# Reworked start-up of a GNN edge kernel: DMAs split by partition count, earlier source gathers, reordered SP queue, and a shifted one-hot step

A Trainium2 kernel in raw Bass, reviewed for correctness before it was run.

## The reference

~~~python
import numpy as np
import jax
import jax.numpy as jnp
def _softmax(x, axis=-1):
    return jax.nn.softmax(x, axis=axis)
def _gelu(x):
    return jax.nn.gelu(x, approximate=True)
def _silu(x):
    return jax.nn.silu(x)
def _sigmoid(x):
    return jax.nn.sigmoid(x)
def _layernorm(x, axis=-1, eps=1e-05):
    m = jnp.mean(x, axis=axis, keepdims=True)
    v = jnp.var(x, axis=axis, keepdims=True)
    return (x - m) / jnp.sqrt(v + eps)
def _scatter_add(tgt, idx, src, axis=0):
    return tgt.at[idx].add(src)
def _segment_sum(src, seg, n):
    return jax.ops.segment_sum(src, seg, n)
kernel_name = 'mk_gnn_preln_d1_gnn_r8_3a1a56'
def setup_inputs(seed: int=0):
    np.random.seed(seed)
    _w = jnp.asarray
    def _rec_inputs():
        import jax
        import jax.numpy as jnp
        _gk = jax.random.key(seed)
        x = -0.0009044 + 1 * jax.random.normal(jax.random.fold_in(_gk, 1), (12500, 32), jnp.float32)
        src = jax.random.randint(jax.random.fold_in(_gk, 2), (400000,), 0, 12500, jnp.int32)
        dst = jax.random.randint(jax.random.fold_in(_gk, 3), (400000,), 0, 12500, jnp.int32)
        _o = jnp.argsort(dst, stable=True)
        src = src[_o]
        dst = dst[_o]
        edge_attr_32 = 0.000196303 + 1.00016 * jax.random.normal(jax.random.fold_in(_gk, 11), (400000, 32), jnp.float32)
        return (x, src, dst, edge_attr_32)
    x, src, dst, edge_attr_32 = _rec_inputs()
    def _L0_gnn_setup():
        import jax, jax.numpy as jnp
        import numpy as np
        N_NODES = 6250
        N_EDGES = 100000
        X_DIM = 32
        E_DIM = 32
        HID = 64
        OUT = 32
        key = jax.random.key(seed)
        ks = jax.random.split(key, 6)
        x = jax.random.normal(ks[0], (N_NODES, X_DIM), dtype=jnp.float32)
        edge_index = jax.random.randint(ks[1], (2, N_EDGES), 0, N_NODES, dtype=jnp.int64)
        edge_attr = jax.random.normal(ks[2], (N_EDGES, E_DIM), dtype=jnp.float32)
        in_dim = 2 * X_DIM + E_DIM
        W1 = jax.random.normal(ks[3], (in_dim, HID), dtype=jnp.float32) * (1.0 / np.sqrt(in_dim))
        b1 = jnp.zeros((HID,), dtype=jnp.float32)
        W2 = jax.random.normal(ks[4], (HID, OUT), dtype=jnp.float32) * (1.0 / np.sqrt(HID))
        b2 = jnp.zeros((OUT,), dtype=jnp.float32)
        return {'x': x, 'edge_index': edge_index, 'edge_attr': edge_attr, 'W1': W1, 'b1': b1, 'W2': W2, 'b2': b2}
    _L0_gnn_all = _L0_gnn_setup()
    _L0_gnn_in = {k: v for k, v in _L0_gnn_all.items() if k in ('W1', 'b1', 'W2', 'b2')}
    del _L0_gnn_all
    return {'x': x, 'src': src, 'dst': dst, 'edge_attr_32': edge_attr_32, 'L0_gnn_W1': _L0_gnn_in['W1'], 'L0_gnn_b1': _L0_gnn_in['b1'], 'L0_gnn_W2': _L0_gnn_in['W2'], 'L0_gnn_b2': _L0_gnn_in['b2']}
def reference(x, src, dst, edge_attr_32, L0_gnn_W1, L0_gnn_b1, L0_gnn_W2, L0_gnn_b2):
    import jax
    import jax.numpy as jnp
    def _L0_gnn_ref(x, edge_index, edge_attr, W1, b1, W2, b2):
        import jax, jax.numpy as jnp
        import numpy as np
        N_NODES = 6250
        N_EDGES = 100000
        X_DIM = 32
        E_DIM = 32
        HID = 64
        OUT = 32
        num_nodes = x.shape[0]
        rol, col = (edge_index[0], edge_index[1])
        e_feat = jnp.concatenate([x[rol], x[col], edge_attr], axis=-1)
        h = jax.nn.relu(e_feat @ W1 + b1)
        v = h @ W2 + b2
        x_cand = jax.ops.segment_max(v, col, num_segments=num_nodes)
        return jnp.maximum(x_cand, x[:, -v.shape[-1]:])
    edge_index = jnp.stack([src, dst])
    h = jnp.maximum(_layernorm(x, axis=-1), 0.0)
    x = x + _L0_gnn_ref(h, edge_index, edge_attr_32, L0_gnn_W1, L0_gnn_b1, L0_gnn_W2, L0_gnn_b2)
    return x
_drawn_inputs = setup_inputs
def setup_inputs(seed=0):
    import zlib
    import numpy as np
    out = dict(_drawn_inputs(seed))
    spreads = {'L0_gnn_b1': (0.0, 0.1), 'L0_gnn_b2': (0.0, 0.1)}
    factors = {}
    for name, (base, spread) in spreads.items():
        noise = np.random.default_rng([zlib.crc32(name.encode()), seed]).standard_normal(out[name].shape)
        drawn = base * np.exp(spread * noise) if base else spread * noise
        out[name] = jnp.asarray(drawn.astype(out[name].dtype))
    for name, factor in factors.items():
        out[name] = (out[name] * factor).astype(out[name].dtype)
    return out
~~~

## The kernel before

This version passed the check below.

Parts that the change does not touch are left out, as marked.

~~~python
import itertools
from contextlib import ExitStack
import concourse.bass as bass
from concourse import mybir
F32, BF16, I16, I32, U32 = mybir.dt.float32, mybir.dt.bfloat16, mybir.dt.int16, mybir.dt.int32, mybir.dt.uint32
ALU = mybir.AluOpType
ACT = mybir.ActivationFunctionType
AX_X = mybir.AxisListType.X
N, E, F, HID = 12500, 400000, 32, 64
EPS = 1e-5
P = 128
D = 16
BIG = 1.5e38
A = 4
LANES = P // A
R = 16
BLK = LANES * R
PAIRS = -(-E // (2 * A * BLK))
AHEAD = 7
EARLY = 3
LEN = 2 * PAIRS * BLK
assert LANES == F == 32 and A * LEN >= E and PAIRS % (2 * AHEAD) == 0
STARTS = [a * ((E - LEN) // (A - 1)) for a in range(A - 1)] + [E - LEN]
STEPS = [STARTS[a] - STARTS[a - 1] for a in range(1, A)]
assert all(0 < s < LEN for s in STEPS)
PICKS = 3
GATHERS = R - PICKS
GATHERED = GATHERS * LANES
PICKED = PICKS * LANES
WIDE = A * PICKED
PARTS = 3
FOLD = 4
FOLD_BITS = FOLD.bit_length() - 1
TILES = -(-N // (FOLD * P))
CT = 5
CHUNKS = TILES // CT
RING = 2
assert CHUNKS * CT == TILES and N % FOLD == 0 and FOLD == 1 << FOLD_BITS and FOLD * F == P and WIDE <= 512
NJ = -(-N // P)
NP = P * NJ
TAIL = N - (P - 1) * NJ
HB = 7
NHB = NJ // HB
assert HB * NHB == NJ and NHB % 2 == 0 and 0 < TAIL <= NJ
SEARCH = 640
HALF = SEARCH // 2
BP, BT = 125, 5
BLOCKS = E // SEARCH
BE = BT * SEARCH
assert BP * BT == BLOCKS and BLOCKS * SEARCH == E
ZCOL = 1000
ZDMAS = E * F // (P * ZCOL)
CLEARS_IN_FLIGHT = 3
assert ZDMAS * P * ZCOL == E * F
def wait(eng, sem, v):
    if not isinstance(v, int) or v > 0:
        eng.wait_ge(sem, v)
def build(nc, x, src, dst, edge_attr, W1, b1, W2, b2, out):
    ctx = ExitStack()
    with ctx:
        def sb(name, shape, dt=F32):
            return ctx.enter_context(nc.sbuf_tensor(name, shape, dt))
        def bank(name):
            return ctx.enter_context(nc.psum_tensor(name, [P, 512], F32))
        def sem(name):
            return ctx.enter_context(nc.semaphore(name))
        def dram(name, shape, dt=F32):
            return nc.dram_tensor(name, shape, dt, kind="Internal").ap()
# ... lines 69 to 134 left out
        ps_layers = ctx.enter_context(nc.psum_tensor("ps_layers", [P, A, 512], F32))
# ... lines 136 to 139 left out
        FB = 2 * HB
        ps_floor = [t[:, 0:FB * F].rearrange("p (j f) -> p j f", f=F) for t in (*ps_hid, *ps_rows, ps_first[0])]
        assert FB * len(ps_floor) == NJ
        ps_carry = ps_first[1][:, 0:(A - 1) * F].rearrange("p (a f) -> p a f", f=F)
        ps_b2 = ps_first[1][:, (A - 1) * F:A * F]
        x_loaded, dst_loaded = sem("x_loaded"), sem("dst_loaded")
        weights_loaded, starts_loaded, picks_read = sem("weights_loaded"), sem("starts_loaded"), sem("picks_read")
        h_written, mask_written, picks_written = sem("h_written"), sem("mask_written"), sem("picks_written")
        rows_cleared = [sem(f"rows_cleared{c}") for c in range(CLEARS_IN_FLIGHT)]
        low_row_written, start_rows_read, start_rows_written = sem("low_row_written"), sem("start_rows_read"), sem("start_rows_written")
        next_shifted = sem("next_shifted")
        zeros_made, low_made, numbers_made = sem("zeros_made"), sem("low_made"), sem("numbers_made")
        pads_made, ln_step, std_made, h_made = sem("pads_made"), sem("ln_step"), sem("std_made"), sem("h_made")
        node_ready, mask_step, rise_step = sem("node_ready"), sem("mask_step"), sem("rise_step")
        ends_ready, steps_made, searched, counted = sem("ends_ready"), sem("steps_made"), sem("searched"), sem("counted")
        first_made, place_step, scatter_staged = sem("first_made"), sem("place_step"), sem("scatter_staged")
        rows_scattered = sem("rows_scattered")
        pick_step, table_padded, table_loaded, table_step = sem("pick_step"), sem("table_padded"), sem("table_loaded"), sem("table_step")
        def by_slot(name):
            return [sem(f"{name}{s}") for s in range(2)]
        ea_loaded, first_loaded = by_slot("ea_loaded"), by_slot("first_loaded")
        ix_loaded = [sem(f"ix_loaded{s}") for s in range(AHEAD)]
        mask_loaded, picks_loaded, max_stored = by_slot("mask_loaded"), by_slot("picks_loaded"), by_slot("max_stored")
        src_gathered = [[sem(f"src_gathered{s}{g}") for g in range(2)] for s in range(AHEAD)]
        gathers_begun, loads_begun = sem("gathers_begun"), sem("loads_begun")
        ea_turned, first_turned, src_turned, dst_filled = sem("ea_turned"), sem("first_turned"), sem("src_turned"), sem("dst_filled")
        onehot_made, onehot_used, rows_masked = sem("onehot_made"), sem("onehot_used"), sem("rows_masked")
        hid_summed, hid_made, v_summed, layers_begun = sem("hid_summed"), sem("hid_made"), sem("v_summed"), sem("layers_begun")
        max_scanned, max_turned, ends_set = sem("max_scanned"), sem("max_turned"), sem("ends_set")
        carry_loaded, gather_staged, floors_begun, floor_step, floor_made = sem("carry_loaded"), sem("gather_staged"), sem("floors_begun"), sem("floor_step"), sem("floor_made")
        out_step, out_made = sem("out_step"), sem("out_made")
        max_gathered, out_written = by_slot("max_gathered"), sem("out_written")
        def chunk(a):
            return slice(a * LANES, (a + 1) * LANES)
        def row_view(t, a, start):
            return bass.AP(t.tensor, start * F, [[R * F, LANES], [2 * BLK * F, PAIRS], [BLK * F, 2], [1, R * F]])
        ea_view = [row_view(edge_attr, a, STARTS[a]) for a in range(A)]
        first_view = [row_view(first_rows, a, STARTS[a]) for a in range(A)]
        max_view = [row_view(run_max, a, a * LEN) for a in range(A)]
        ix_view = [bass.AP(src.tensor, STARTS[a], [[GATHERS, LANES], [2 * BLK, PAIRS], [BLK, 2], [1, GATHERS]]).bitcast(U32) for a in range(A)]
        mask_view = [bass.AP(mask_dram.tensor, STARTS[a], [[0, LANES], [2 * BLK, PAIRS], [1, 2 * BLK]]) for a in range(A)]
        picks_view = bass.AP(picks_dram.tensor, 0, [[0, P], [4 * WIDE, PAIRS], [1, 4 * WIDE]])
        ea_rows = rows_in[:, 0]
        first_rows_in = rows_in[:, 1]
        max_rows = rows_in[:, 2]
        mask_rows_in = mask_in[:, :, :, :].rearrange("p s g e -> p s (g e)")
        picks_in = picks[:, :, :, :, :].rearrange("p s k g w -> p s (k g w)")
        x_rows = x[0:(P - 1) * NJ, :].rearrange("(p j) f -> p j f", j=NJ)
        x_tail = x[(P - 1) * NJ:N, :].rearrange("(p j) f -> p j f", p=1)
        out_rows = out[0:(P - 1) * NJ, :].rearrange("(p j) f -> p j f", j=NJ)
        out_tail = out[(P - 1) * NJ:N, :].rearrange("(p j) f -> p j f", p=1)
        def by_rows(t, r):
            return t.rearrange("p (l r) -> p r l", r=r)
        def all_cleared(eng):
            for c in range(CLEARS_IN_FLIGHT):
                eng.wait_ge(rows_cleared[c], D * len(range(c, ZDMAS, CLEARS_IN_FLIGHT)))
        def staged(hb):
            return max(hb * HB - 1, 0), NJ if hb == NHB - 1 else (hb + 1) * HB - 1
        def all_stored(eng):
            for s in range(2):
# ... lines 200 to 202 left out
        def _(sp):
            cleared = first_rows[0:E, :].rearrange("n f -> (n f)").rearrange("(z p c) -> z p c", p=P, c=ZCOL)
            def clear(z0, z1):
                for z in range(z0, z1):
                    wait(sp, rows_cleared[z % CLEARS_IN_FLIGHT], D * (z // CLEARS_IN_FLIGHT))
                    sp.dma_start(cleared[z], zeros[:, :]).then_inc(rows_cleared[z % CLEARS_IN_FLIGHT], D)
            def load_indices(j, slot):
                for a in range(A):
                    sp.dma_start(src_ix[chunk(a), slot:slot + 1], ix_view[a][:, bass.ds(j, 1)]).then_inc(ix_loaded[slot], D)
            def load_edges(j, slot):
                for a in range(A):
                    sp.dma_start(ea_rows[chunk(a), slot:slot + 1], ea_view[a][:, bass.ds(j, 1)]).then_inc(ea_loaded[slot], D)
            def load_first(j, slot):
                for a in range(A):
                    sp.dma_start(first_rows_in[chunk(a), slot:slot + 1], first_view[a][:, bass.ds(j, 1)]).then_inc(first_loaded[slot], D)
            def load_mask(j, slot):
                for a in range(A):
                    sp.dma_start(mask_rows_in[chunk(a), slot:slot + 1], mask_view[a][:, bass.ds(j, 1)]).then_inc(mask_loaded[slot], D)
            def load_picks(j, slot):
                sp.dma_start(picks_in[:, slot:slot + 1], picks_view[:, bass.ds(j, 1)]).then_inc(picks_loaded[slot], D)
            sp.dma_start(x_sb[0:96], x_rows[0:96]).then_inc(x_loaded, D)
            sp.wait_ge(pads_made, 1)
            sp.dma_start(x_sb[96:P - 1], x_rows[96:P - 1]).then_inc(x_loaded, D)
            sp.dma_start(x_sb[P - 1:P, 0:TAIL], x_tail).then_inc(x_loaded, D)
            sp.dma_start(dst_i[:, SEARCH:SEARCH + BE], dst.rearrange("(p e) -> p e", p=BP)).then_inc(dst_loaded, D)
            sp.dma_start(dst_i[1:BP, 0:SEARCH], bass.AP(dst.tensor, BE - SEARCH, [[BE, BP - 1], [1, SEARCH]])).then_inc(dst_loaded, D)
            sp.wait_ge(zeros_made, 1)
            clear(0, 2)
            for j in range(EARLY):
                load_indices(j, j)
            sp.wait_ge(h_made, 1)
            sp.dma_start(h_dram.rearrange("(p j) f -> p j f", p=P), h_sb[:, :, :]).then_inc(h_written, D)
            clear(2, 6)
            sp.wait_ge(pick_step, 3)
            sp.dma_start(picks_dram, pick_split[:, :, :].rearrange("j k w -> j (k w)")).then_inc(picks_written, D)
            sp.wait_ge(mask_step, 3)
            sp.dma_start(mask_dram.rearrange("(p e) -> p e", p=BP), mask[:, :]).then_inc(mask_written, D)
            sp.wait_ge(h_written, D)
            sp.wait_ge(table_padded, 1)
            full = N // (FOLD * P)
            h_columns = h_dram.rearrange("(c q) f -> c (q f)", q=FOLD)
            sp.dma_start(table_f[:, 0:full, :], h_columns[0:full * P, :].rearrange("(t p) f -> p t f", p=P)).then_inc(table_loaded, D)
            sp.dma_start(table_f[0:N // FOLD - full * P, full, :], h_columns[full * P:N // FOLD, :]).then_inc(table_loaded, D)
            sp.wait_ge(first_made, 3)
            sp.dma_start(first[0:P - 1, NJ:NJ + 1], first[1:P, 0:1], allow_slow_non_contiguous=True).then_inc(next_shifted, D)
            for j in range(EARLY, AHEAD):
                load_indices(j, j)
            sp.wait_ge(picks_written, D)
            for j in range(2):
                load_picks(j, j)
            sp.wait_ge(low_made, 1)
            sp.dma_start(run_max[A * LEN:A * LEN + 1, :], low_row[:, :]).then_inc(low_row_written, D)
            clear(6, ZDMAS)
            all_cleared(sp)
            sp.wait_ge(start_rows_read, D)
            for a in range(A):
                sp.dma_start(first_rows[STARTS[a]:STARTS[a] + 1, :], start_rows[a:a + 1, :]).then_inc(start_rows_written, D)
            sp.wait_ge(mask_written, D)
            for j in range(2):
                load_mask(j, j)
            sp.wait_ge(searched, NJ)
            sp.sem_inc(loads_begun, 1)
            for j in range(2):
                load_edges(j, j)
            sp.wait_ge(rows_scattered, D * NJ)
            sp.sem_inc(loads_begun, 1)
            for j in range(2):
                load_first(j, j)
            def store(j, slot):
                sp.wait_ge(max_turned, j * 2 + 2)
                sp.sem_inc(loads_begun, 1)
                for a in range(A):
                    sp.dma_start(max_view[a][:, bass.ds(j, 1)], max_rows[chunk(a), slot:slot + 1]).then_inc(max_stored[slot], D)
            def feed(j, k, turn, loads=True, indices=True):
                slot = k % 2
                if loads:
# ... lines 279 to 287 left out
                if indices:
                    for g in range(2):
                        sp.wait_ge(src_gathered[k % AHEAD][g], turn * (2 * D * GATHERS) + (k // AHEAD + 1) * (D * GATHERS))
                        sp.sem_inc(loads_begun, 1)
                    load_indices(j + AHEAD, k % AHEAD)
# ... lines 293 to 297 left out
            TURNS = PAIRS // (2 * AHEAD)
            with sp.Fori(0, TURNS - 1) as i:
                for k in range(2 * AHEAD):
                    feed(i * (2 * AHEAD) + k, k, i)
            for k in range(2 * AHEAD):
                j = (TURNS - 1) * 2 * AHEAD + k
                feed(j, k, TURNS - 1, loads=j + 2 < PAIRS, indices=j + AHEAD < PAIRS)
            all_stored(sp)
            for a in range(1, A):
                sp.dma_start(carry[:, a - 1, :], bass.AP(run_max.tensor, ((a - 1) * LEN + STEPS[a - 1]) * F, [[0, P], [1, F]])).then_inc(carry_loaded, D)
            for hb in range(1, NHB, 2):
                sp.wait_ge(out_made, hb + 1)
                cols = slice((hb - 1) * HB, (hb + 1) * HB)
                sp.dma_start(out_rows[:, cols, :], out_sb[0:P - 1, cols, :]).then_inc(out_written, D)
                if cols.start < TAIL:
                    tail = slice(cols.start, min(cols.stop, TAIL))
                    sp.dma_start(out_tail[:, tail, :], out_sb[P - 1:P, tail, :]).then_inc(out_written, D)
            sp.wait_ge(out_written, D * (NHB // 2 + -(-TAIL // (2 * HB))))
        @block_.gpsimd
        def _(pool):
            pool.memset(zeros[:, :], 0.0).then_inc(zeros_made, 1)
            pool.iota(node_i[:, :], pattern=[[1, NJ]], base=0, channel_multiplier=NJ).then_inc(numbers_made, 1)
            pool.iota(node_row_i, pattern=[[1, HB], [NJ, P]], base=0, channel_multiplier=0).then_inc(numbers_made, 1)
            pool.iota(column_i[:, :], pattern=[[P, TILES]], base=0, channel_multiplier=1).then_inc(numbers_made, 1)
            pool.memset(low_row[:, :], -BIG).then_inc(low_made, 1)
            def gather_row(slot, g, r):
                pool.indirect_dma_start(
                    out=src_in[:, slot, g, r, :], out_offset=None, in_=h_dram[:, :],
                    in_offset=bass.IndirectOffsetOnAxis(ap=src_ix[:, slot, g, r:r + 1], axis=0),
                ).then_inc(src_gathered[slot][g], D)
            def gather_pair(slot, turn):
                pool.wait_ge(ix_loaded[slot], (A * D) * turn + A * D)
                pool.sem_inc(gathers_begun, 1)
                for g in range(2):
                    for r in range(GATHERS):
                        gather_row(slot, g, r)
            pool.wait_ge(starts_loaded, D * (2 * A - 1))
            pool.wait_ge(h_written, D)
            pool.indirect_dma_start(out=start_rows[:, :], out_offset=None, in_=h_dram[:, :],
                                    in_offset=bass.IndirectOffsetOnAxis(ap=start_ix[:, 0:1], axis=0)).then_inc(start_rows_read, D)
            for j in range(EARLY):
                gather_pair(j, 0)
            pool.wait_ge(start_rows_written, A * D)
            all_cleared(pool)
            for j in range(EARLY, AHEAD):
                pool.wait_ge(ix_loaded[j], A * D)
            between = iter([(j, g, r) for j in range(EARLY, AHEAD) for g in range(2) for r in range(GATHERS)])
            for hb in range(NHB):
                pool.wait_ge(scatter_staged, hb + 1)
                pool.sem_inc(gathers_begun, 1)
                for j in range(*staged(hb)):
                    pool.indirect_dma_start(
                        out=first_rows[:, :], out_offset=bass.IndirectOffsetOnAxis(ap=scatter_ix[:, j:j + 1], axis=0),
                        in_=h_sb[:, j, :], in_offset=None,
                    ).then_inc(rows_scattered, D)
                    for slot, g, r in itertools.islice(between, 1):
                        gather_row(slot, g, r)
            for slot, g, r in between:
                gather_row(slot, g, r)
            with pool.Fori(1, PAIRS // AHEAD) as i:
                for slot in range(AHEAD):
                    pool.wait_ge(src_turned, i * (2 * AHEAD) + (slot * 2 + 2 - 2 * AHEAD))
                    pool.sem_inc(gathers_begun, 1)
                    gather_pair(slot, i)
            all_stored(pool)
            pool.wait_ge(low_row_written, D)
            pool.wait_ge(gather_staged, 1)
            for hb in range(NHB):
                if hb >= 2:
                    pool.wait_ge(out_made, hb - 1)
                    pool.sem_inc(gathers_begun, 1)
                for k in range(HB):
                    j = hb * HB + k
                    pool.indirect_dma_start(
# ... lines 372 to 375 left out
        def _(act):
            for a in range(A):
                act.dma_start(pick_i[:, :, a, :], bass.AP(src.tensor, STARTS[a] + GATHERED, [[2 * BLK, PAIRS], [BLK, 2], [1, PICKED]])).then_inc(picks_read, D)
            for a in range(A):
                act.dma_start(start_ix[a:a + 1, :], dst[STARTS[a]:STARTS[a] + 1].rearrange("(o e) -> o e", o=1).bitcast(U32)).then_inc(starts_loaded, D)
                if a:
                    act.dma_start(start_i[:, a - 1:a], bass.AP(dst.tensor, STARTS[a], [[0, P], [1, 1]]),
                                  allow_slow_non_contiguous=True).then_inc(starts_loaded, D)
            for a in range(A):
                act.dma_start(w_src[chunk(a), :], W1[0:F, :]).then_inc(weights_loaded, D)
                act.dma_start(w_dst[chunk(a), :], W1[F:2 * F, :]).then_inc(weights_loaded, D)
                act.dma_start(w_edge[chunk(a), :], W1[2 * F:3 * F, :]).then_inc(weights_loaded, D)
            for g in range(2):
                act.dma_start(w_out[g * HID:(g + 1) * HID, :], W2).then_inc(weights_loaded, D)
                act.dma_start(b1_col[g * HID:(g + 1) * HID, :], b1.rearrange("(f o) -> f o", o=1)).then_inc(weights_loaded, D)
            act.dma_start(b2_row[:, :], bass.AP(b2.tensor, 0, [[0, P], [1, F]])).then_inc(weights_loaded, D)
            act.wait_ge(ln_step, 7)
            nc.scalar.activation(std[:, :], var[:, :], ACT.Sqrt).then_inc(std_made, 1)
            act.wait_ge(node_ready, 2)
            for j in range(NJ):
# ... lines 396 to 418 left out
        def _(pe):
# ... lines 420 to 471 left out
            def layer_two(j):
# ... lines 473 to 478 left out
                mm.then_inc(v_summed, 1)
            def pair(j, slot, ahead=True):
                layer_one(j, slot)
                if ahead:
# ... lines 483 to 492 left out
                pair(j, j)
            with pe.Fori(1, PAIRS // 2 - 1) as i:
                for slot in range(2):
                    pair(i * 2 + slot, slot)
            for slot in range(2):
                pair(PAIRS - 2 + slot, slot, ahead=False)
        @block_.vector
        def _(dve):
            V = nc.vector
            V.memset(x_sb[96:P, TAIL:NJ, :], 0.0).then_inc(pads_made, 1)
            V.memset(dst_i[0:1, 0:SEARCH], 0).then_inc(rise_step, 1)
            V.memset(first[:, NJ:NJ + 1], float(E)).then_inc(first_made, 1)
            V.memset(dst_t[:, 1, 1, BLK - 1:BLK], 0.0).then_inc(ends_set, 1)
            V.memset(max_t[:, 1, BLK - 1:BLK], -BIG).then_inc(ends_set, 1)
            V.memset(table_f[:, TILES - 1, :], 0.0).then_inc(table_padded, 1)
            dve.wait_ge(numbers_made, 3)
            V.tensor_copy(node[:, :], node_i[:, :]).then_inc(node_ready, 1)
            V.tensor_copy(column[:, :], column_i[:, :]).then_inc(table_step, 1)
            for q in range(FOLD):
                V.memset(fold[q * F:(q + 1) * F, :], float(q)).then_inc(table_step, 1)
            dve.wait_ge(node_ready, 1)
            V.tensor_scalar(below_node[:, :], node[:, :], -0.5, None, ALU.add).then_inc(node_ready, 1)
            V.tensor_copy(node_row[:, :], node_row_i).then_inc(ends_ready, 1)
            dve.wait_ge(x_loaded, 3 * D)
            V.tensor_reduce(mean[:, :], x_sb[:, :, :], AX_X, ALU.add).then_inc(ln_step, 1)
            dve.wait_ge(ln_step, 1)
            V.tensor_scalar(mean[:, :], mean[:, :], 1.0 / F, None, ALU.mult).then_inc(ln_step, 1)
            dve.wait_ge(ln_step, 2)
            dve.wait_ge(ends_ready, 1)
            V.tensor_tensor(centred, x_sb[:, :, :], mean[:, :].unsqueeze(2).broadcast_to([P, NJ, F]), ALU.subtract).then_inc(ln_step, 1)
            dve.wait_ge(ln_step, 3)
            dve.wait_ge(table_padded, 1)
            V.tensor_tensor(squared, centred, centred, ALU.mult).then_inc(ln_step, 1)
            dve.wait_ge(ln_step, 4)
            V.tensor_reduce(var[:, :], squared, AX_X, ALU.add).then_inc(ln_step, 1)
            dve.wait_ge(ln_step, 5)
            V.tensor_scalar(var[:, :], var[:, :], 1.0 / F, EPS, ALU.mult, ALU.add).then_inc(ln_step, 2)
            dve.wait_ge(std_made, 1)
            V.reciprocal(rstd[:, :], std[:, :]).then_inc(ln_step, 1)
            dve.wait_ge(ln_step, 8)
            V.scalar_tensor_tensor(out=h_sb[:, :, :], in0=centred, scalar=0.0,
                                   in1=rstd[:, :].unsqueeze(2).broadcast_to([P, NJ, F]),
                                   op0=ALU.max, op1=ALU.mult).then_inc(h_made, 1)
            V.memset(table_f[:, TILES - 1, :], 0.0).then_inc(table_padded, 1)
            dve.wait_ge(dst_loaded, 2 * D)
            dve.wait_ge(rise_step, 1)
            V.tensor_copy(dst_16[:, :], dst_i).then_inc(rise_step, 1)
            V.tensor_copy(ends[:, :], dst_i[:, 0:BE].rearrange("p (t e) -> p t e", e=SEARCH)[:, :, SEARCH - 1]).then_inc(ends_ready, 1)
            dve.wait_ge(rise_step, 2)
            V.tensor_tensor(rise[:, :], dst_16[:, SEARCH:SEARCH + BE], dst_16[:, 0:BE], ALU.subtract).then_inc(rise_step, 1)
            dve.wait_ge(ends_ready, 2)
            V.memset(ends[0:1, 0:1], -1.0).then_inc(ends_ready, 1)
            V.memset(rise_hi[:, :, SEARCH:SEARCH + 1], 1.0).then_inc(rise_step, 1)
            dve.wait_ge(rise_step, 4)
            rises = rise[:, :].rearrange("p (t e) -> p t e", e=SEARCH)
            V.tensor_copy(rise_hi[:, :, 0:SEARCH], rises).then_inc(rise_step, 1)
            dve.wait_ge(rise_step, 5)
            V.tensor_tensor(rise_lo[:, :, :], rises, rise_hi[:, :, 0:SEARCH], ALU.subtract).then_inc(rise_step, 1)
            dve.wait_ge(ends_ready, 3)
            for hb in range(NHB):
                V.tensor_scalar(ends_by[:, hb, :], ends[:, :], float(-hb * HB), None, ALU.add).then_inc(ends_ready, 1)
            dve.wait_ge(rise_step, 6)
            dve.wait_ge(ends_ready, 3 + NHB)
            def make_steps(hb):
                wait(dve, searched, (hb - 1) * HB)
                for t in range(BT):
                    made = V.tensor_scalar(step[:, hb % 2, t, :], node_row[:, :], ends_by[:, hb, t:t + 1], None, ALU.is_gt)
# ... lines 560 to 562 left out
            dve.wait_ge(picks_read, A * D)
            V.tensor_copy(pick_16[:, :], pick_i[:, :, :, :].rearrange("j g a e -> j (g a e)")).then_inc(pick_step, 1)
            dve.wait_ge(pick_step, 1)
            V.tensor_scalar(pick_split[:, 0, :], pick_16[:, :], FOLD_BITS, None, ALU.logical_shift_right).then_inc(pick_step, 1)
            V.tensor_scalar(pick_split[:, 1, :], pick_16[:, :], FOLD - 1, None, ALU.bitwise_and).then_inc(pick_step, 1)
            V.tensor_tensor(mask[:, :], dst_i[:, SEARCH:SEARCH + BE], dst_i[:, SEARCH - 1:SEARCH + BE - 1], ALU.is_equal).then_inc(mask_step, 1)
            dve.wait_ge(mask_step, 1)
            V.tensor_scalar(mask[:, :], mask[:, :], 2 * BIG, -BIG, ALU.mult, ALU.add).then_inc(mask_step, 2)
            def split_table(part):
                V.tensor_copy(table[:, :, part, :], table_f).then_inc(table_step, 1)
# ... lines 573 to 576 left out
            def place(hb):
                found = slice(hb * HB, (hb + 1) * HB)
                dve.wait_ge(counted, (hb + 1) * HB * 2)
                V.tensor_scalar(tmp[:, found], above[:, found], 0.5, float(-HALF), ALU.mult, ALU.add).then_inc(place_step, 1)
                dve.wait_ge(place_step, 5 * hb + 1)
                V.scalar_tensor_tensor(out=first[:, found], in0=block[:, found], scalar=float(SEARCH), in1=tmp[:, found],
                                       op0=ALU.mult, op1=ALU.add).then_inc(first_made, 2)
                dve.wait_ge(first_made, 2 * hb + 3)
                if hb == NHB - 1:
                    dve.wait_ge(next_shifted, D)
                lo, hi = staged(hb)
                cols = slice(lo, hi)
                V.tensor_tensor(empty[:, cols], first[:, cols], nxt[:, cols], ALU.is_equal).then_inc(place_step, 1)
                V.scalar_tensor_tensor(out=tmp[:, cols], in0=node[:, cols], scalar=float(E), in1=first[:, cols],
                                       op0=ALU.add, op1=ALU.subtract).then_inc(place_step, 1)
                dve.wait_ge(place_step, 5 * hb + 3)
                V.tensor_tensor(tmp[:, cols], tmp[:, cols], empty[:, cols], ALU.mult).then_inc(place_step, 1)
                dve.wait_ge(place_step, 5 * hb + 4)
                V.tensor_tensor(scatter_at[:, cols], tmp[:, cols], first[:, cols], ALU.add).then_inc(place_step, 1)
                dve.wait_ge(place_step, 5 * hb + 5)
                V.tensor_copy(scatter_ix[:, cols], scatter_at[:, cols]).then_inc(scatter_staged, 1)
            for hb in range(NHB):
                place(hb)
                if hb + 2 < NHB:
# ... lines 601 to 603 left out
                if 1 <= hb <= PARTS:
                    split_table(hb - 1)
            def one_hot(j, slot, c):
                n = j * CHUNKS + c
                wait(dve, onehot_used, n - (RING - 1))
# ... lines 609 to 613 left out
            def mask_rows(j, slot):
                wait(dve, hid_summed, j * A - A)
                dve.wait_ge(onehot_used, j * CHUNKS + CHUNKS)
                for g in range(2):
                    V.scalar_tensor_tensor(out=picked_rows[:, slot, g, :], in0=picks[:, slot, 1, g, :], scalar=fold[:, 0:1],
                                           in1=ps_rows[g][:, 0:WIDE], op0=ALU.is_equal, op1=ALU.mult).then_inc(rows_masked, 1)
            def turn_src(j, k, turn):
                wait(dve, hid_summed, j * A)
                for g in range(2):
                    dve.wait_ge(src_gathered[k % AHEAD][g], turn * (2 * D * GATHERS) + (k // AHEAD + 1) * (D * GATHERS))
                    V.transpose(by_rows(src_t[:, g, :], GATHERS), src_in[:, k % AHEAD, g, :, :]).then_inc(src_turned, 1)
            def turn_edges(j, slot, turn):
                wait(dve, hid_summed, j * A - A)
                dve.wait_ge(ea_loaded[slot], turn * (A * D) + A * D)
                for g in range(2):
                    V.transpose(by_rows(ea_t[:, slot, g, :], R), ea_in[:, slot, g, :, :]).then_inc(ea_turned, 1)
                dve.wait_ge(first_loaded[slot], turn * (A * D) + A * D)
                dve.wait_ge(mask_loaded[slot], turn * (A * D) + A * D)
                for g in range(2):
                    wait(dve, dst_filled, j * 2 + (g - 1))
                    V.transpose(by_rows(ps_first[g][:, :], R), first_in[:, slot, g, :, :]).then_inc(first_turned, 1)
                for g in range(2):
                    dve.wait_ge(first_turned, j * 2 + (g + 1))
                    wait(dve, dst_filled, j * 2 + g)
                    V.tensor_tensor_scan(dst_t[:, slot, g, :], mask_in[:, slot, g, :], ps_first[g][:, :],
                                         dst_t[:, slot, 0, BLK - 1:BLK] if g else dst_t[:, 1 - slot, 1, BLK - 1:BLK],
                                         ALU.min, ALU.max).then_inc(dst_filled, 1)
            def find_max(j, slot, turn, again):
                dve.wait_ge(v_summed, j + 1)
                if again:
                    dve.wait_ge(max_stored[slot], turn * (A * D))
                for g in range(2):
                    wait(dve, max_turned, j * 2 + (g - 1))
# ... lines 647 to 651 left out
            def place_last():
                n = 5 * NHB
                V.tensor_scalar(last[:, :], nxt[:, :], -1.0, None, ALU.add).then_inc(place_step, 1)
                n += 1
                dve.wait_ge(place_step, n)
                V.tensor_copy(gather_at[:, :], last[:, :]).then_inc(place_step, 1)
                n += 1
                for a in range(1, A):
                    V.tensor_scalar(tmp[:, :], last[:, :], float(STARTS[a]), float(LEN - STEPS[a - 1]), ALU.is_ge, ALU.mult).then_inc(place_step, 1)
                    n += 1
                    dve.wait_ge(place_step, n)
                    V.tensor_tensor(gather_at[:, :], gather_at[:, :], tmp[:, :], ALU.add).then_inc(place_step, 1)
                    n += 1
                    dve.wait_ge(place_step, n)
                V.tensor_scalar(tmp[:, :], gather_at[:, :], -1.0, float(A * LEN), ALU.mult, ALU.add).then_inc(place_step, 1)
                n += 1
                dve.wait_ge(place_step, n)
# ... lines 669 to 679 left out
                for a in range(A - 1):
                    V.tensor_scalar(at_start[:, a, :], node[:, :], start_node[:, a:a + 1], None, ALU.is_equal).then_inc(place_step, 1)
            dve.wait_ge(mask_step, 3)
            dve.wait_ge(rise_step, 2)
            dve.wait_ge(picks_loaded[0], D)
# ... lines 685 to 694 left out
            def pair(j, k, turn, again, ahead=True, following=True):
                slot = k % 2
                of_slot = turn * AHEAD + k // 2
                if following:
                    mask_rows(j + 1, 1 - slot)
                if ahead:
                    dve.wait_ge(picks_loaded[slot], of_slot * D + 2 * D)
                    one_hot(j + 2, slot, 0)
                    one_hot(j + 2, slot, 1)
                if following:
                    turn_edges(j + 1, 1 - slot, of_slot + slot)
                if ahead:
                    one_hot(j + 2, slot, 2)
                find_max(j, slot, of_slot, again)
                if ahead:
                    one_hot(j + 2, slot, 3)
                    one_hot(j + 2, slot, 4)
                if following:
                    turn_src(j + 1, (k + 1) % (2 * AHEAD), turn + (k + 1) // (2 * AHEAD))
            TURNS = PAIRS // (2 * AHEAD)
            for k in range(2 * AHEAD):
                pair(k, k, 0, k >= 2)
            with dve.Fori(1, TURNS - 1) as i:
                for k in range(2 * AHEAD):
                    pair(i * (2 * AHEAD) + k, k, i, True)
            for k in range(2 * AHEAD):
                j = (TURNS - 1) * 2 * AHEAD + k
                pair(j, k, TURNS - 1, True, ahead=j + 2 < PAIRS, following=j + 1 < PAIRS)
            dve.wait_ge(weights_loaded, D * (3 * A + 5))
            dve.wait_ge(dst_filled, 2 * PAIRS)
# ... lines 725 to 740 left out
            for hb in range(NHB):
                cols = slice(hb * HB, (hb + 1) * HB)
                got = gathered_max[:, hb % 2, :, :]
                dve.wait_ge(max_gathered[hb % 2], D * HB * (hb // 2 + 1))
                V.tensor_tensor(got, got, ps_b2.unsqueeze(1).broadcast_to([P, HB, F]), ALU.add).then_inc(out_step, 1)
                dve.wait_ge(out_step, 2 * hb + 1)
                V.tensor_tensor(got, got, ps_floor[hb // 2][:, (hb % 2) * HB:(hb % 2 + 1) * HB, :], ALU.max).then_inc(out_step, 1)
                dve.wait_ge(out_step, 2 * hb + 2)
                V.tensor_tensor(out_sb[:, cols, :], got, x_sb[:, cols, :], ALU.add).then_inc(out_made, 1)
_INS = ['x', 'src', 'dst', 'edge_attr_32', 'L0_gnn_W1', 'L0_gnn_b1', 'L0_gnn_W2', 'L0_gnn_b2']
_OUTS = [((N, F), 'float32')]
def kernel(**inputs):
# ... lines 753 to 758 left out
    for name in _INS:
        a = _np.ascontiguousarray(inputs[name])
        arrays[f"in_{name}_dram"] = a
        args.append(nc.dram_tensor(f"in_{name}_dram", a.shape, _mybir.dt.from_np(a.dtype), kind="ExternalInput").ap())
    for i, (shape, dtype) in enumerate(_OUTS):
        dt = _mybir.dt.from_np(_np.dtype(dtype))
        args.append(nc.dram_tensor(f"out_{i}_dram", shape, dt, kind="ExternalOutput").ap())
# ... lines 766 to 770 left out
~~~

## The change

The change shortens the phase before the main edge loop. Transfers over 127, 125 or 124 partitions are cut into a 112-partition piece and a remainder so that most of each transfer spreads over all DMA engines, and the padding of `x_sb` is filled by a DMA instead of a memset. Index loads for five pairs are fetched in one batch under their own semaphore so that five pairs can be gathered early. The clears of `first_rows` are spread through the waiting time on the SP queue, with the table load placed ahead of the picks and mask stores, and one one-hot build moves ahead of `find_max`.

~~~diff
--- before.py
+++ after.py
@@ -1,5 +1,4 @@
-import itertools
 from contextlib import ExitStack
 import concourse.bass as bass
 from concourse import mybir
 F32, BF16, I16, I32, U32 = mybir.dt.float32, mybir.dt.bfloat16, mybir.dt.int16, mybir.dt.int32, mybir.dt.uint32
@@ -16,9 +15,9 @@
 R = 16
 BLK = LANES * R
 PAIRS = -(-E // (2 * A * BLK))
 AHEAD = 7
-EARLY = 3
+EARLY = 5
 LEN = 2 * PAIRS * BLK
 assert LANES == F == 32 and A * LEN >= E and PAIRS % (2 * AHEAD) == 0
 STARTS = [a * ((E - LEN) // (A - 1)) for a in range(A - 1)] + [E - LEN]
 STEPS = [STARTS[a] - STARTS[a - 1] for a in range(1, A)]
@@ -40,9 +39,10 @@
 NP = P * NJ
 TAIL = N - (P - 1) * NJ
 HB = 7
 NHB = NJ // HB
-assert HB * NHB == NJ and NHB % 2 == 0 and 0 < TAIL <= NJ
+assert HB * NHB == NJ and NHB % 2 == 0 and 0 < TAIL < NJ
+PIECE = 112
 SEARCH = 640
 HALF = SEARCH // 2
 BP, BT = 125, 5
 BLOCKS = E // SEARCH
@@ -148,9 +148,9 @@
         rows_cleared = [sem(f"rows_cleared{c}") for c in range(CLEARS_IN_FLIGHT)]
         low_row_written, start_rows_read, start_rows_written = sem("low_row_written"), sem("start_rows_read"), sem("start_rows_written")
         next_shifted = sem("next_shifted")
         zeros_made, low_made, numbers_made = sem("zeros_made"), sem("low_made"), sem("numbers_made")
-        pads_made, ln_step, std_made, h_made = sem("pads_made"), sem("ln_step"), sem("std_made"), sem("h_made")
+        ln_step, std_made, h_made, early_ix_loaded = sem("ln_step"), sem("std_made"), sem("h_made"), sem("early_ix_loaded")
         node_ready, mask_step, rise_step = sem("node_ready"), sem("mask_step"), sem("rise_step")
         ends_ready, steps_made, searched, counted = sem("ends_ready"), sem("steps_made"), sem("searched"), sem("counted")
         first_made, place_step, scatter_staged = sem("first_made"), sem("place_step"), sem("scatter_staged")
         rows_scattered = sem("rows_scattered")
@@ -185,8 +185,12 @@
         mask_rows_in = mask_in[:, :, :, :].rearrange("p s g e -> p s (g e)")
         picks_in = picks[:, :, :, :, :].rearrange("p s k g w -> p s (k g w)")
         x_rows = x[0:(P - 1) * NJ, :].rearrange("(p j) f -> p j f", j=NJ)
         x_tail = x[(P - 1) * NJ:N, :].rearrange("(p j) f -> p j f", p=1)
+        x_fill = x[0:NJ - TAIL, :].rearrange("(p j) f -> p j f", p=1)
+        dst_rows = dst.rearrange("(p e) -> p e", p=BP)
+        dst_before = bass.AP(dst.tensor, BE - SEARCH, [[BE, BP - 1], [1, SEARCH]])
+        mask_rows_out = mask_dram.rearrange("(p e) -> p e", p=BP)
         out_rows = out[0:(P - 1) * NJ, :].rearrange("(p j) f -> p j f", j=NJ)
         out_tail = out[(P - 1) * NJ:N, :].rearrange("(p j) f -> p j f", p=1)
         def by_rows(t, r):
             return t.rearrange("p (l r) -> p r l", r=r)
@@ -219,46 +223,53 @@
                 for a in range(A):
                     sp.dma_start(mask_rows_in[chunk(a), slot:slot + 1], mask_view[a][:, bass.ds(j, 1)]).then_inc(mask_loaded[slot], D)
             def load_picks(j, slot):
                 sp.dma_start(picks_in[:, slot:slot + 1], picks_view[:, bass.ds(j, 1)]).then_inc(picks_loaded[slot], D)
-            sp.dma_start(x_sb[0:96], x_rows[0:96]).then_inc(x_loaded, D)
-            sp.wait_ge(pads_made, 1)
-            sp.dma_start(x_sb[96:P - 1], x_rows[96:P - 1]).then_inc(x_loaded, D)
+            sp.dma_start(x_sb[0:PIECE], x_rows[0:PIECE]).then_inc(x_loaded, D)
+            sp.dma_start(x_sb[PIECE:P - 1], x_rows[PIECE:P - 1]).then_inc(x_loaded, D)
             sp.dma_start(x_sb[P - 1:P, 0:TAIL], x_tail).then_inc(x_loaded, D)
-            sp.dma_start(dst_i[:, SEARCH:SEARCH + BE], dst.rearrange("(p e) -> p e", p=BP)).then_inc(dst_loaded, D)
-            sp.dma_start(dst_i[1:BP, 0:SEARCH], bass.AP(dst.tensor, BE - SEARCH, [[BE, BP - 1], [1, SEARCH]])).then_inc(dst_loaded, D)
+            sp.dma_start(x_sb[P - 1:P, TAIL:NJ], x_fill).then_inc(x_loaded, D)
+            sp.dma_start(dst_i[0:PIECE, SEARCH:SEARCH + BE], dst_rows[0:PIECE]).then_inc(dst_loaded, D)
+            sp.dma_start(dst_i[PIECE:BP, SEARCH:SEARCH + BE], dst_rows[PIECE:BP]).then_inc(dst_loaded, D)
+            sp.dma_start(dst_i[1:1 + PIECE, 0:SEARCH], dst_before[0:PIECE]).then_inc(dst_loaded, D)
+            sp.dma_start(dst_i[1 + PIECE:BP, 0:SEARCH], dst_before[PIECE:BP - 1]).then_inc(dst_loaded, D)
+            for a in range(A):
+                sp.dma_start(src_ix[chunk(a), 0:EARLY], ix_view[a][:, 0:EARLY]).then_inc(early_ix_loaded, D)
             sp.wait_ge(zeros_made, 1)
-            clear(0, 2)
-            for j in range(EARLY):
-                load_indices(j, j)
+            clear(0, 14)
             sp.wait_ge(h_made, 1)
             sp.dma_start(h_dram.rearrange("(p j) f -> p j f", p=P), h_sb[:, :, :]).then_inc(h_written, D)
-            clear(2, 6)
-            sp.wait_ge(pick_step, 3)
-            sp.dma_start(picks_dram, pick_split[:, :, :].rearrange("j k w -> j (k w)")).then_inc(picks_written, D)
-            sp.wait_ge(mask_step, 3)
-            sp.dma_start(mask_dram.rearrange("(p e) -> p e", p=BP), mask[:, :]).then_inc(mask_written, D)
+            clear(14, 20)
             sp.wait_ge(h_written, D)
             sp.wait_ge(table_padded, 1)
             full = N // (FOLD * P)
             h_columns = h_dram.rearrange("(c q) f -> c (q f)", q=FOLD)
             sp.dma_start(table_f[:, 0:full, :], h_columns[0:full * P, :].rearrange("(t p) f -> p t f", p=P)).then_inc(table_loaded, D)
             sp.dma_start(table_f[0:N // FOLD - full * P, full, :], h_columns[full * P:N // FOLD, :]).then_inc(table_loaded, D)
+            clear(20, 24)
+            sp.wait_ge(pick_step, 3)
+            sp.dma_start(picks_dram, pick_split[:, :, :].rearrange("j k w -> j (k w)")).then_inc(picks_written, D)
+            clear(24, 28)
+            sp.wait_ge(mask_step, 3)
+            sp.dma_start(mask_rows_out[0:PIECE], mask[0:PIECE, :]).then_inc(mask_written, D)
+            sp.dma_start(mask_rows_out[PIECE:BP], mask[PIECE:BP, :]).then_inc(mask_written, D)
+            sp.wait_ge(low_made, 1)
+            sp.dma_start(run_max[A * LEN:A * LEN + 1, :], low_row[:, :]).then_inc(low_row_written, D)
+            clear(28, 60)
             sp.wait_ge(first_made, 3)
-            sp.dma_start(first[0:P - 1, NJ:NJ + 1], first[1:P, 0:1], allow_slow_non_contiguous=True).then_inc(next_shifted, D)
-            for j in range(EARLY, AHEAD):
-                load_indices(j, j)
+            sp.dma_start(first[0:PIECE, NJ:NJ + 1], first[1:1 + PIECE, 0:1], allow_slow_non_contiguous=True).then_inc(next_shifted, D)
+            sp.dma_start(first[PIECE:P - 1, NJ:NJ + 1], first[1 + PIECE:P, 0:1], allow_slow_non_contiguous=True).then_inc(next_shifted, D)
             sp.wait_ge(picks_written, D)
             for j in range(2):
                 load_picks(j, j)
-            sp.wait_ge(low_made, 1)
-            sp.dma_start(run_max[A * LEN:A * LEN + 1, :], low_row[:, :]).then_inc(low_row_written, D)
-            clear(6, ZDMAS)
+            clear(60, ZDMAS)
+            for j in range(EARLY, AHEAD):
+                load_indices(j, j)
             all_cleared(sp)
             sp.wait_ge(start_rows_read, D)
             for a in range(A):
                 sp.dma_start(first_rows[STARTS[a]:STARTS[a] + 1, :], start_rows[a:a + 1, :]).then_inc(start_rows_written, D)
-            sp.wait_ge(mask_written, D)
+            sp.wait_ge(mask_written, 2 * D)
             for j in range(2):
                 load_mask(j, j)
             sp.wait_ge(searched, NJ)
             sp.sem_inc(loads_begun, 1)
@@ -307,13 +318,14 @@
                 sp.dma_start(carry[:, a - 1, :], bass.AP(run_max.tensor, ((a - 1) * LEN + STEPS[a - 1]) * F, [[0, P], [1, F]])).then_inc(carry_loaded, D)
             for hb in range(1, NHB, 2):
                 sp.wait_ge(out_made, hb + 1)
                 cols = slice((hb - 1) * HB, (hb + 1) * HB)
-                sp.dma_start(out_rows[:, cols, :], out_sb[0:P - 1, cols, :]).then_inc(out_written, D)
+                sp.dma_start(out_rows[0:PIECE, cols, :], out_sb[0:PIECE, cols, :]).then_inc(out_written, D)
+                sp.dma_start(out_rows[PIECE:P - 1, cols, :], out_sb[PIECE:P - 1, cols, :]).then_inc(out_written, D)
                 if cols.start < TAIL:
                     tail = slice(cols.start, min(cols.stop, TAIL))
                     sp.dma_start(out_tail[:, tail, :], out_sb[P - 1:P, tail, :]).then_inc(out_written, D)
-            sp.wait_ge(out_written, D * (NHB // 2 + -(-TAIL // (2 * HB))))
+            sp.wait_ge(out_written, D * (2 * (NHB // 2) + -(-TAIL // (2 * HB))))
         @block_.gpsimd
         def _(pool):
             pool.memset(zeros[:, :], 0.0).then_inc(zeros_made, 1)
             pool.iota(node_i[:, :], pattern=[[1, NJ]], base=0, channel_multiplier=NJ).then_inc(numbers_made, 1)
@@ -325,9 +337,12 @@
                     out=src_in[:, slot, g, r, :], out_offset=None, in_=h_dram[:, :],
                     in_offset=bass.IndirectOffsetOnAxis(ap=src_ix[:, slot, g, r:r + 1], axis=0),
                 ).then_inc(src_gathered[slot][g], D)
             def gather_pair(slot, turn):
-                pool.wait_ge(ix_loaded[slot], (A * D) * turn + A * D)
+                if turn is None:
+                    pool.wait_ge(early_ix_loaded, A * D)
+                else:
+                    pool.wait_ge(ix_loaded[slot], (A * D) * turn + (0 if slot < EARLY else A * D))
                 pool.sem_inc(gathers_begun, 1)
                 for g in range(2):
                     for r in range(GATHERS):
                         gather_row(slot, g, r)
@@ -335,26 +350,21 @@
             pool.wait_ge(h_written, D)
             pool.indirect_dma_start(out=start_rows[:, :], out_offset=None, in_=h_dram[:, :],
                                     in_offset=bass.IndirectOffsetOnAxis(ap=start_ix[:, 0:1], axis=0)).then_inc(start_rows_read, D)
             for j in range(EARLY):
-                gather_pair(j, 0)
+                gather_pair(j, None)
             pool.wait_ge(start_rows_written, A * D)
             all_cleared(pool)
-            for j in range(EARLY, AHEAD):
-                pool.wait_ge(ix_loaded[j], A * D)
-            between = iter([(j, g, r) for j in range(EARLY, AHEAD) for g in range(2) for r in range(GATHERS)])
             for hb in range(NHB):
                 pool.wait_ge(scatter_staged, hb + 1)
                 pool.sem_inc(gathers_begun, 1)
                 for j in range(*staged(hb)):
                     pool.indirect_dma_start(
                         out=first_rows[:, :], out_offset=bass.IndirectOffsetOnAxis(ap=scatter_ix[:, j:j + 1], axis=0),
                         in_=h_sb[:, j, :], in_offset=None,
                     ).then_inc(rows_scattered, D)
-                    for slot, g, r in itertools.islice(between, 1):
-                        gather_row(slot, g, r)
-            for slot, g, r in between:
-                gather_row(slot, g, r)
+            for j in range(EARLY, AHEAD):
+                gather_pair(j, 0)
             with pool.Fori(1, PAIRS // AHEAD) as i:
                 for slot in range(AHEAD):
                     pool.wait_ge(src_turned, i * (2 * AHEAD) + (slot * 2 + 2 - 2 * AHEAD))
                     pool.sem_inc(gathers_begun, 1)
@@ -498,9 +508,8 @@
                 pair(PAIRS - 2 + slot, slot, ahead=False)
         @block_.vector
         def _(dve):
             V = nc.vector
-            V.memset(x_sb[96:P, TAIL:NJ, :], 0.0).then_inc(pads_made, 1)
             V.memset(dst_i[0:1, 0:SEARCH], 0).then_inc(rise_step, 1)
             V.memset(first[:, NJ:NJ + 1], float(E)).then_inc(first_made, 1)
             V.memset(dst_t[:, 1, 1, BLK - 1:BLK], 0.0).then_inc(ends_set, 1)
             V.memset(max_t[:, 1, BLK - 1:BLK], -BIG).then_inc(ends_set, 1)
@@ -512,9 +521,9 @@
                 V.memset(fold[q * F:(q + 1) * F, :], float(q)).then_inc(table_step, 1)
             dve.wait_ge(node_ready, 1)
             V.tensor_scalar(below_node[:, :], node[:, :], -0.5, None, ALU.add).then_inc(node_ready, 1)
             V.tensor_copy(node_row[:, :], node_row_i).then_inc(ends_ready, 1)
-            dve.wait_ge(x_loaded, 3 * D)
+            dve.wait_ge(x_loaded, 4 * D)
             V.tensor_reduce(mean[:, :], x_sb[:, :, :], AX_X, ALU.add).then_inc(ln_step, 1)
             dve.wait_ge(ln_step, 1)
             V.tensor_scalar(mean[:, :], mean[:, :], 1.0 / F, None, ALU.mult).then_inc(ln_step, 1)
             dve.wait_ge(ln_step, 2)
@@ -533,9 +542,9 @@
             V.scalar_tensor_tensor(out=h_sb[:, :, :], in0=centred, scalar=0.0,
                                    in1=rstd[:, :].unsqueeze(2).broadcast_to([P, NJ, F]),
                                    op0=ALU.max, op1=ALU.mult).then_inc(h_made, 1)
             V.memset(table_f[:, TILES - 1, :], 0.0).then_inc(table_padded, 1)
-            dve.wait_ge(dst_loaded, 2 * D)
+            dve.wait_ge(dst_loaded, 4 * D)
             dve.wait_ge(rise_step, 1)
             V.tensor_copy(dst_16[:, :], dst_i).then_inc(rise_step, 1)
             V.tensor_copy(ends[:, :], dst_i[:, 0:BE].rearrange("p (t e) -> p t e", e=SEARCH)[:, :, SEARCH - 1]).then_inc(ends_ready, 1)
             dve.wait_ge(rise_step, 2)
@@ -582,9 +591,9 @@
                 V.scalar_tensor_tensor(out=first[:, found], in0=block[:, found], scalar=float(SEARCH), in1=tmp[:, found],
                                        op0=ALU.mult, op1=ALU.add).then_inc(first_made, 2)
                 dve.wait_ge(first_made, 2 * hb + 3)
                 if hb == NHB - 1:
-                    dve.wait_ge(next_shifted, D)
+                    dve.wait_ge(next_shifted, 2 * D)
                 lo, hi = staged(hb)
                 cols = slice(lo, hi)
                 V.tensor_tensor(empty[:, cols], first[:, cols], nxt[:, cols], ALU.is_equal).then_inc(place_step, 1)
                 V.scalar_tensor_tensor(out=tmp[:, cols], in0=node[:, cols], scalar=float(E), in1=first[:, cols],
@@ -704,11 +713,11 @@
                 if following:
                     turn_edges(j + 1, 1 - slot, of_slot + slot)
                 if ahead:
                     one_hot(j + 2, slot, 2)
+                    one_hot(j + 2, slot, 3)
                 find_max(j, slot, of_slot, again)
                 if ahead:
-                    one_hot(j + 2, slot, 3)
                     one_hot(j + 2, slot, 4)
                 if following:
                     turn_src(j + 1, (k + 1) % (2 * AHEAD), turn + (k + 1) // (2 * AHEAD))
             TURNS = PAIRS // (2 * AHEAD)
~~~

## The check

The check is the build for the chip, then a run in the instruction-level simulator with its race detector on. The run must end, and the outputs must be finite and agree with the reference within bounds. The ways it can end:

A. it passes
B. a data race: two accesses to the same memory (SBUF, PSUM or DRAM) that nothing orders, a PSUM bank conflict among them
C. a semaphore race: a wait that different increments can meet, or an increment or clear that is not ordered with a wait and can change what the wait sees
D. deadlock or hang: instructions wait on each other for ever, whether the build finds the cycle, the simulator stops, or the run times out
E. NaN or inf turns up in an output or on the way
F. wrong values: finite, but they differ from the reference by more than the check allows
G. a read of memory that was never written or still holds another tile's data, or an access out of bounds
H. the build refuses the kernel: no space, an operand or instruction that the hardware rules do not allow, or a check of the builder such as low-precision accumulation
I. the chip stops the program with an error

## The review, before the run

**Split transfers.** The DMA page of the Trainium skill says the engine count must divide the slowest dimension. By that rule 127 partitions run on one engine and 112 on sixteen.
- `x_loaded`: four DMAs, wait `4 * D`. TAIL = 54, so `x_fill` supplies rows 0..43 to columns 54..97 of partition 127, and every byte of `x_sb` is written.
- Pad nodes now carry real h values. Their rows scatter to E + node, the table reads only N // FOLD columns, and the pads are never stored, so this is harmless.
- `dst_loaded`: four DMAs, wait `4 * D`. `dst_before` has 124 rows, going to partitions 1..112 and 113..124. The memset covers partition 0 only.
- `next_shifted` and `mask_written`: two DMAs each, waits `2 * D`.
- `out_written`: 7·2 + 4 = 18 increments of D, and the formula gives 18.

**Indices.** The batched load is [32, 5, 2, 13]. On the DRAM side the steps 1024 × 5 and 512 × 2 merge to 512 × 10. `early_ix_loaded` reaches 64 and is waited for at 64. For slots 0..4, `ix_loaded` first rises when `feed` loads pair slot + 7, so turn 1 waits for 64. Slots 5 and 6 wait for 128. Both are right.

**Early gathers into slots 3 and 4.** These now start after `h_written`. A shared home for `src_in` is the worry. `dst_i` is 15360 bytes and four slots are 13312, so sharing would also have hit slot 2, which the earlier version already gathered early. `table_f` is read by `split_table`, and nothing ordered those reads against the gathers into slot 3 in the earlier version. `centred` is dead once h is made. These views appear safe.

**Clears and progress.** The ranges 0–14–20–24–28–60–100 cover ZDMAS = 100. No SP wait depends on a later SP instruction. Pool needs `ix_loaded[5]` and `ix_loaded[6]` only after the scatters, and SP issues those loads before `start_rows_written`.

**One-hot.** Chunk 3 waits until chunks 0 and 1 of the same pair are used. PE should reach those without `find_max(j)`. The PE body is not shown, so a small doubt remains.

**Table load: least trusted.** DVE writes the last table tile twice with `V.memset(table_f[:, TILES - 1, :], 0.0).then_inc(table_padded, 1)`. The first write is at the start. The second is after h, evidently because `squared` overlays `table_f`: DVE waits for `table_padded` 1 before writing `squared`.

SP waits only `sp.wait_ge(table_padded, 1)`, which the first memset already satisfies. It then loads `table_f[0:N // FOLD - full * P, full, :]`. Here full = 24 = TILES - 1, and 3125 - 3072 = 53 partitions. Both operations write tile 24 of partitions 0..52.

Before the change, SP had already waited for `pick_step` 3 and `mask_step` 3. DVE raises both after the second memset, so the weak threshold was covered. Now the SP sequence is `h_made`, h store, `clear(14, 20)`, `h_written`, `table_padded` 1, then the load.

`h_made` is raised by the instruction before the second memset. `h_written` and `rows_cleared` come from DMAs that owe nothing to that memset. So no semaphore edge runs from the second memset to the load.

In real time the memset almost certainly finishes while the h store is in flight, so the values would be right. A detector that credits a wait only with the increments needed to meet it sees two unordered writes. One that joins everything the semaphore has received so far would miss it.

The second increment cannot make the wait ambiguous, because both come from DVE in order. `scatter_staged` already ran ahead of its waits in the same way, so a semaphore report is less likely than a data race. The repair is `sp.wait_ge(table_padded, 2)`.

Chances: A 0.26, B 0.60, C 0.05, D 0.03, E 0.01, F 0.02, G 0.01, H 0.02, I 0.00.

Forecast: B

## The result

The version failed with a data race.

~~~text
RaceCondition: Single-core race (core 0)
WRITE(work) without proper synchronization with prior op WRITE(work) which is DVE instruction #22, but this WRITE is only synchronized with DVE instructions through #21. The current op is SDMA packets on HWDGE queue of SP (qSPDynamicHW) engines 0 (#33 on engine 0).
Prior Instruction I-7885 : DVE Memset out=[dt.float32@work_set+6272:[[6400, 128], [1, 128]]] mode=Const constant=0  update:S[table_padded]++1
Current Instruction I-107 :  SP DMACopy out=[dt.float32@work_set+6272:[[6400, 53], [1, 128]]] in=[dt.float32@h_dram_set+393216:[[128, 53], [1, 128]]] queue=qSPDynamicHW mode=Copy oob_is_err=True cce_op=AluOpType.bypass single_packet=False ant_dge_precooked=True  update:S[table_loaded]+=16
~~~

## The repair

A later version passed the same check. Against the failing version:

~~~diff
--- before.py
+++ after.py
@@ -234,19 +234,19 @@
             sp.dma_start(dst_i[1 + PIECE:BP, 0:SEARCH], dst_before[PIECE:BP - 1]).then_inc(dst_loaded, D)
             for a in range(A):
                 sp.dma_start(src_ix[chunk(a), 0:EARLY], ix_view[a][:, 0:EARLY]).then_inc(early_ix_loaded, D)
             sp.wait_ge(zeros_made, 1)
             clear(0, 14)
             sp.wait_ge(h_made, 1)
             sp.dma_start(h_dram.rearrange("(p j) f -> p j f", p=P), h_sb[:, :, :]).then_inc(h_written, D)
             clear(14, 20)
             sp.wait_ge(h_written, D)
-            sp.wait_ge(table_padded, 1)
+            sp.wait_ge(table_padded, 2)
             full = N // (FOLD * P)
             h_columns = h_dram.rearrange("(c q) f -> c (q f)", q=FOLD)
             sp.dma_start(table_f[:, 0:full, :], h_columns[0:full * P, :].rearrange("(t p) f -> p t f", p=P)).then_inc(table_loaded, D)
             sp.dma_start(table_f[0:N // FOLD - full * P, full, :], h_columns[full * P:N // FOLD, :]).then_inc(table_loaded, D)
             clear(20, 24)
             sp.wait_ge(pick_step, 3)
             sp.dma_start(picks_dram, pick_split[:, :, :].rearrange("j k w -> j (k w)")).then_inc(picks_written, D)
             clear(24, 28)
             sp.wait_ge(mask_step, 3)
~~~

## Why

The fault is a semaphore threshold that an earlier event already satisfies. The change exposed it by moving the table load forward in the SP queue.

DVE executes `V.memset(table_f[:, TILES - 1, :], 0.0).then_inc(table_padded, 1)` twice. The first is among the opening memsets. The second comes directly after the `scalar_tensor_tensor` that raises `h_made`. DVE also executes `dve.wait_ge(table_padded, 1)` just before it writes `squared`. That suggests `squared` overlays part of `table_f` and the padding must be written again. The layout lines are left out, so the overlay is inferred.

SP waits for `sp.wait_ge(table_padded, 1)`, which the first memset meets. It then loads tile `full`. With N = 12500, FOLD = 4 and P = 128, `full` is 24, which is TILES - 1. The load covers 3125 - 3072 = 53 partitions.

The message matches. The current write has 53 partitions of 128 elements. Its source offset 393216 is 3072 * 128, so it is the second table load. The prior write is a 128-partition memset that updates `table_padded`.

The DVE numbers identify which memset. Counting data instructions in code order from one, and leaving out waits:
- The first `table_f` memset is number 5.
- The `h_sb` instruction is number 21.
- The second memset is number 22.

The report says SP is synchronized through #21 and not with #22. That is what `sp.wait_ge(h_made, 1)` provides. Nothing after it adds DVE progress: `h_written` and `rows_cleared` are DMA completions, and `table_padded` at 1 stands for instruction 5.

In the earlier version SP reached this point only after `sp.wait_ge(pick_step, 3)` and `sp.wait_ge(mask_step, 3)`. DVE raises both after the second memset, so those waits ordered the load although neither was about the table. The change placed the table load ahead of both and left the threshold at 1.

The first table load, `table_f[:, 0:full, :]`, ends before tile 24 and does not touch the second memset. Any earlier `squared` write is ordered through `h_made`.

The repair changes one line, to `sp.wait_ge(table_padded, 2)`. Both increments come from DVE in order, so the value 2 requires the second memset to have completed. This cures the missing order and does not merely silence the report. It adds no cycle, because that memset depends on nothing that SP issues after this wait.

The split transfers, the index batch, the spread clears and the moved one-hot step have nothing to do with this failure. The repaired version keeps them all and passed the same check.

The evidence does not settle whether the output of the failing version would have been numerically right. The run stopped at the race.

## On a chip

The missing order is real on a chip: if the memset landed after the load, it would zero 53 partitions of the last table tile, so node rows 12288 to 12499 would be picked as zeros. In practice this looks unlikely, because the load follows the completion of the h store, and the Trainium skill's DMA page gives a DMA about 2 µs of fixed cost, while its VectorE page gives a memset one cycle per element, here 128 elements. This rests on the code and those pages; no chip run is shown.

## The review in hindsight

The review was right on the letter and on the line. The deciding step was to notice that `table_padded` is raised twice, that the wait asks only for 1, and then to look for another edge from the second memset to the load: "So no semaphore edge runs from the second memset to the load." It also found why the earlier version passed, namely the waits on `pick_step` and `mask_step` that used to stand before the load. The repair it proposed is the one that was made.

It held back some probability because it was unsure whether the detector credits a wait only with the increments needed to meet it. The report, with its "only synchronized with DVE instructions through #21", shows that here it does not count the second memset.

One safe verdict was thinner than it sounded. The argument about `dst_i` and slot 2 of `src_in` compares only sizes and so assumes that both buffers start at the same place, which was not established. The repaired version passed with those gathers in place, so the verdict itself was not wrong.

## What to carry to other kernels

When a transfer is moved earlier in a queue, list every wait it used to stand behind, including those for unrelated data, and ask which orderings only those waits supplied. When a buffer is written twice and both writes raise the same semaphore, a reader or overwriter that needs the second must be ordered after the second write, so check whether all its waits can be met without that write. A threshold of 1 is met by the first write, and a likely finish in time is not an ordering.
